# A change to a kernel

A Trainium2 kernel in raw Bass. Each change is traced through the code before it is run; then its result is given, and at the end why.

## The inputs

The reference program's inputs, by name, type and shape:

~~~text
L0_attn_u: float32 [2, 1024, 128]
L0_attn_in_proj_w: float32 [776, 128]
L0_attn_conv1d_w: float32 [512, 1, 7]
L0_attn_conv1d_b: float32 [512]
L0_attn_dt_bias: float32 [4]
L0_attn_A_log: float32 [4]
L0_attn_D_w: float32 [4, 256]
L0_attn_D_b: float32 [4]
L0_attn_rms_w: float32 [256]
L0_attn_outproj_w: float32 [128, 256]
L0_ffn_ln1_w: float32 [4, 128]
L0_ffn_ln2_w: float32 [4, 128]
L0_ffn_wq: float32 [4, 128, 1024]
L0_ffn_wk: float32 [4, 128, 256]
L0_ffn_wv: float32 [4, 128, 256]
L0_ffn_wo: float32 [4, 1024, 128]
L0_ffn_wr: float32 [4, 128, 8]
L0_ffn_wg: float32 [4, 8, 128, 256]
L0_ffn_wu: float32 [4, 8, 128, 256]
L0_ffn_wd: float32 [4, 8, 256, 128]
~~~

## The kernel

This version passes the check below. Parts that the changes do not touch are left out, as marked.

~~~python
from contextlib import ExitStack
import numpy as np
import concourse.bass as bass
from concourse import mybir
F32 = mybir.dt.float32
F32R = mybir.dt.float32r
BF16 = mybir.dt.bfloat16
U32 = mybir.dt.uint32
ALU = mybir.AluOpType
ACT = mybir.ActivationFunctionType
AX = mybir.AxisListType
P = 128
BATCH, SEQ, DM = 2, 1024, 128
TOK = BATCH * SEQ
NT = TOK // P
TB = SEQ // P
CW = 512
NC4 = TOK // CW
SH, SP, SN = 4, 64, 64
DI = SH * SP
TAPS = 7
PAD = TAPS // 2
RMS_EPS = 1e-5
LAYERS, NH, NKV, HD, FF, NE = 4, 16, 4, 64, 256, 8
# ... lines 25 to 27 left out
WLAY = 2 + NE + NKV * HD
WEXP = 3 * FF
THETA, EPS = 10000.0, 1e-5
CLIP = 100.0
QT_ORDER = [3, 4, 2, 5, 1, 6, 0, 7]
UNITS = [(b, p, qt, hh) for b in range(BATCH) for p in range(REP // 2) for qt in QT_ORDER for hh in range(2)]
NU = len(UNITS)
# ... lines 35 to 37 left out
NCH = len(CHUNKS)
LAG_N, LAG_T, LAG_PV = 1, 3, 2
R_PROB, R_PT = 5, 4
ROPES = SEQ // CW * 3
# ... lines 42 to 48 stand in the diff
def chunk(u, part):
    n = CHUNK_OF.get((u % NU, part))
    return None if n is None else u // NU * NCH + n
def last_chunk(u):
# ... lines 53 to 56 left out
        return u - R_PROB
    return u - r - 1 - (NU - 1 - r) % R_PROB if u >= NU else None
def side(s, last):
    if s < 0 or s % NU not in SIDE:
# ... lines 61 to 67 stand in the diff
    return (it + item[2]) * 2 + (1 if item[0] == "b1" else 2)
def side_before(s, last):
    while s > 0:
        s -= 1
        if side(s, last):
            return side(s, last)
    return None
ARENA = 20480
GU = NC4 * 2
ITER_GU, ITER_Y = 2 * GU, 2 * NC4
# ... lines 78 to 83 stand in the diff
    return None if e is None or last and e == 2 else m // ITER_GU * 2 + e
def item_before(m):
    n = m - 1
    while n >= 0 and M_BANKS[n % ITER_GU] != M_BANKS[m % ITER_GU]:
        n -= 1
    return n
def build(nc, u_tok, u_feat, w_in, conv_w, w_scan_out, rope, w_attn, w_o, w_layer, w_expert, out):
    with ExitStack() as ctx:
        def sb(name, shape, dt=F32):
            return ctx.enter_context(nc.sbuf_tensor(name, shape, dt))
        def sem(name):
            return ctx.enter_context(nc.semaphore(name))
        x = sb("x", [P, NT, DM])
        x1 = sb("x1", [P, NT, DM])
        hT = sb("hT", [P, TOK])
# ... lines 99 to 104 left out
        h_hi = sb("h_hi", [P, TOK], F32R)
        h_lo = sb("h_lo", [P, TOK], F32R)
        wo = sb("wo", [P, 2, DM])
        wlay = sb("wlay", [P, WLAY])
        wexp = sb("wexp", [P, 2, WEXP])
        ident = sb("ident", [P, P])
# ... lines 111 to 113 left out
        ssq = sb("ssq", [P, NT])
        var = sb("var", [P, NT])
        rstd = sb("rstd", [P, NT])
        mean_var = sb("mean_var", [P, NT, 2])
        bn = sb("bn", [P, 2, 6])
        neg_half = sb("neg_half", [P, NT])
# ... lines 120 to 137 left out
        at = [0]
# ... lines 139 to 152 left out
        v_all = cut(NT, NKV * HD)
# ... lines 154 to 157 left out
        hn = o_t.rearrange("p a b -> p (a b)")[:, 0:TOK].rearrange("p (t d) -> p t d", d=DM)
# ... lines 159 to 169 left out
        flat = proj.rearrange("p a b -> p (a b)")
# ... lines 171 to 207 left out
        ps_s = ctx.enter_context(nc.psum_tensor("ps_s", [P, 2, 2 * CW], F32))
        ps_t = ctx.enter_context(nc.psum_tensor("ps_t", [P, 2, CW], F32))
        ps_o = ctx.enter_context(nc.psum_tensor("ps_o", [P, 2, CW], F32))
        def bank(i):
            if i < 4:
                return ps_s[:, i // 2, (i % 2) * CW:(i % 2 + 1) * CW]
            return (ps_t if i < 6 else ps_o)[:, i % 2, :]
# ... lines 215 to 220 left out
        s_wl = sem("s_wl")
# ... lines 222 to 244 left out
        s_pow = sem("s_pow")
        s_var = sem("s_var")
# ... lines 247 to 253 left out
        s_qlo = sem("s_qlo")
        s_ghi = sem("s_ghi")
        s_glo = sem("s_glo")
        s_hh = sem("s_hh")
        s_hl = sem("s_hl")
        s_hn = sem("s_hn")
        s_nt = sem("s_nt")
        s_ht = sem("s_ht")
        s_vn = sem("s_vn")
        s_v = sem("s_v")
        s_ve = sem("s_ve")
# ... lines 265 to 267 left out
        s_qc = sem("s_qc")
        s_rp = sem("s_rp")
# ... lines 270 to 282 left out
        s_xa = sem("s_xa")
        s_rt = sem("s_rt")
        s_rmax = sem("s_rmax")
        s_alone = sem("s_alone")
        s_clip = sem("s_clip")
        s_rv = sem("s_rv")
# ... lines 289 to 293 left out
        s_ya = sem("s_ya")
# ... lines 295 to 297 left out
            c, b, d = v // 4, v // 2 % 2, v % 2
            return c, b, d, b * TB + (c if d == 0 else TB - 1 - c)
        def rotated(engine, i, n, src):
            c, m = i // 3, n ^ 1
# ... lines 302 to 307 stand in the diff
        @block.sync
        def _(sp):
            sp.dma_start(wsm[:, :], w_in).then_inc(s_in, 16)
            sp.dma_start(hT[:, :], u_feat).then_inc(s_in, 16)
# ... lines 312 to 316 left out
            sp.dma_start(wlay[:, :], w_layer[0]).then_inc(s_wl, 16)
            sp.dma_start(wo[:, :, :], w_o[0]).then_inc(s_wo, 16)
# ... lines 319 to 322 left out
            with sp.Fori(0, LAYERS) as layer:
                with sp.Fori(0, NKV) as g:
                    it = layer * NKV + g
                    sp.wait_ge(s_qlo, it + 1)
                    sp.dma_start(wqkv[:, :], w_attn[it + 1]).then_inc(s_wa, 16)
                    sp.wait_ge(s_ow, it * NC4 + NC4)
                    sp.dma_start(wo[:, :, :], w_o[it + 1]).then_inc(s_wo, 16)
                sp.wait_ge(s_rt, layer + 1)
                sp.dma_start(wlay[:, :], w_layer[layer + 1]).then_inc(s_wl, 16)
                with sp.Fori(0, NE // 2) as e2:
                    it = layer * (NE // 2) + e2
                    for q in range(2):
                        sp.wait_ge(s_dn, it * ITER_Y + (q + 1) * NC4)
# ... lines 336 to 339 left out
            sp.wait_ge(s_out, 16 * NC4)
            sp.wait_ge(s_wa, 16 * (LAYERS * NKV + 1))
            sp.wait_ge(s_wo, 16 * (LAYERS * NKV + 1))
            sp.wait_ge(s_wl, 16 * (LAYERS + 1))
            for q in range(2):
                sp.wait_ge(s_we[q], 16 * (LAYERS * NE // 2 + 1))
        @block.gpsimd
        def _(pool):
# ... lines 348 to 388 left out
            for v in range(NV):
# ... lines 390 to 392 left out
                pool.tensor_tensor(
                    a_u[:, v % 2], tri[:, 2 + d, :].unsqueeze(1).to_broadcast([P, SH, P]),
                    a_dt[:, t, d * SH:(d + 1) * SH].unsqueeze(2).to_broadcast([P, SH, P]), ALU.mult)\
                    .then_inc(s_au, 1)
                if v >= 2:
                    pool.wait_ge(s_y, v - 1)
                pool.tensor_tensor(
                    xw[:, v % 2, :].rearrange("p (h e) -> p h e", h=SH),
# ... lines 401 to 415 stand in the diff
                        pool.wait_ge(s_rs, half * ROPES + i)
                    blocks = 2 if shared else 4
                    for n in range(blocks):
                        if n:
                            pool.wait_ge(s_rp, (half * ROPES + i) * 4 + n * 4 // blocks)
                        rotated(pool, i, n, q_sb[:, i % 2, :]).then_inc(s_rp, 4 // blocks)
                    pool.wait_ge(s_rp, (half * ROPES + i) * 4 + 4)
                    pool.wait_ge(s_rc, half * ROPES + i + 1)
                    pool.tensor_tensor(ra[:, i % 2, :], ra[:, i % 2, :], rb[:, i % 2, :], ALU.add)\
                        .then_inc(s_rs, 1)
                def group_v(it, g, b):
                    half = slice(b * TB, (b + 1) * TB)
                    pool.sem_inc(s_alone, 1)
                    pool.tensor_copy(v_g[:, half, :], v_all[:, half, bass.ts(g, HD)]).then_inc(s_vg, 1)
                    pool.wait_ge(s_vg, it * 2 + b + 1)
                    pool.sem_inc(s_alone, 1)
                def group(it, g, last):
                    for i in range(ROPES):
                        item(it * 2 + 1, i)
                    pool.wait_ge(s_pv, it * NPAIR + 1)
                    group_v(it, g, 1)
                    if not last:
                        for i in range(ROPES):
                            item(it * 2 + 2, i)
# ... lines 440 to 445 stand in the diff
                group_v(layer * NKV, 0, 0)
# ... lines 447 to 454 stand in the diff
                for j in range(4):
                    for c in range(2):
                        i = (b * 4 + j) * 2 + c
                        act.wait_ge(s_pj, i + 1)
                        if b == 1 and c == 0:
                            act.wait_ge(s_conv, j + 1)
                        act.activation(proj[:, j, PAD + c * CW:PAD + (c + 1) * CW], bank(i % 8), ACT.Copy)\
                            .then_inc(s_pje, 1)
                for j in range(4):
                    act.wait_ge(s_conv, b * 4 + j + 1)
                    dst = xbT[:, j, b * SEQ:(b + 1) * SEQ] if j < 3 else c_pad[:, b, 1:SEQ + 1]
                    act.activation(dst, dst, ACT.Silu).then_inc(s_silu, 1)
            for t in range(NT):
                act.wait_ge(s_tr, t + 1)
                act.activation(xb[:, t, :], bank(t % 4)[:, 0:DI + P], ACT.Copy).then_inc(s_tre, 1)
            act.activation(exp_a[:, :], hc[:, 8:16], ACT.Exp).then_inc(s_as, 1)
            act.wait_ge(s_vs, 3)
            act.activation(dt_e[:, :, :], dt_u[:, :, :], ACT.Exp, scale=-1.0).then_inc(s_as, 1)
# ... lines 473 to 491 left out
            for i in range(NT // 2):
                act.wait_ge(s_z, i + 1)
                act.activation(xb[:, 2 * i:2 * i + 2, 0:DI],
                               bank(i % 4).rearrange("p (t d) -> p t d", t=2), ACT.Silu).then_inc(s_zs, 1)
            for i in range(NT // 2):
                act.wait_ge(s_unt, i + 1)
                src = bank(4 + i % 2).rearrange("p (t j n) -> p j t n", t=2, j=2)
                for j in range(2):
                    ins = act.activation(
# ... lines 501 to 513 stand in the diff
            def expert_high(it, e):
                act.wait_ge(s_we[e % 2], (it + e // 2 + 1) * 16)
                act.activation(wg_hi[:, e % 2, :], wexp[:, e % 2, 0:2 * FF], ACT.Copy).then_inc(s_ghi, 1)
# ... lines 517 to 523 stand in the diff
                        act.wait_ge(s_rs, half * ROPES + i - 1)
                    act.activation(q_sb[:, i % 2, :], src, ACT.Copy).then_inc(s_qc, 1)
                def high(b, half, i):
                    c, what = i // 3, i % 3
                    cols = slice(b * SEQ + c * CW, b * SEQ + (c + 1) * CW)
                    act.wait_ge(s_rs, half * ROPES + i + 1)
                    if what == 0:
                        act.activation(k_hi[:, cols], ra[:, i % 2, :], ACT.Copy).then_inc(s_hi, 1)
                    else:
                        h = 2 * (what - 1)
                        act.activation(qs[0:HD, h, cols], ra[0:HD, i % 2, :], ACT.Copy, scale=HD ** -0.5)
                        act.activation(qs[HD:P, h + 1, cols], ra[HD:P, i % 2, :], ACT.Copy,
                                       scale=HD ** -0.5).then_inc(s_hi, 1)
                def steps(it, s0, s1, last=False):
                    for s in range(s0, s1):
                        j2 = s - 1 - LAG_T - LAG_PV
                        if j2 >= 0 and j2 % 2 == 0 and not (last and j2 >= NU):
# ... lines 541 to 544 left out
                            act.activation(o_t[:, p, col:col + P], ps_o[:, 0, j % 4 * P:(j % 4 + 1) * P],
                                           ACT.Copy).then_inc(s_oe, 1)
                        u = s - LAG_T
                        if u >= 0 and not (last and u >= NU):
                            for part in range(2 if chunk(u, 1) else 1):
# ... lines 550 to 554 left out
                                act.activation(prob_t[:, u % R_PT, k0:k1, :],
                                               ps_t[:, n % 2, 0:(k1 - k0) * P].rearrange("p (k n) -> p k n", n=P),
                                               ACT.Copy).then_inc(s_ev, 1)
                        if not (last and s >= NU):
                            act.wait_ge(s_m, it * NU + s + 1)
                            if buffer_before(s) is not None:
# ... lines 561 to 563 left out
                            act.activation(prob[:, u % R_PROB, 0:w], ps_s[:, s % 2, 0:w], ACT.Exp,
                                           bias=negmax[:, u:u + 1], accum_out=rowsum[:, u:u + 1])\
                                .then_inc(s_e, 1)
                        if s == SPLIT:
# ... lines 568 to 595 stand in the diff
                        if last and m >= ITER_GU:
                            continue
                        act.wait_ge(s_gu, it * ITER_GU + m + 1)
                        if m >= 2:
# ... lines 600 to 604 left out
                items(layer * (NE // 2), 0, HEAD_M)
# ... lines 606 to 609 left out
        def _(dve):
            vs = [0]
            def step(ins):
                vs[0] += 1
                ins.then_inc(s_vs, 1)
                dve.wait_ge(s_vs, vs[0])
# ... lines 616 to 618 left out
            for b in range(BATCH):
                for j in range(4):
                    dve.wait_ge(s_pje, (b * 4 + j) * 2 + 2)
                    dst = xbT[:, j, b * SEQ:(b + 1) * SEQ] if j < 3 else c_pad[:, b, 1:SEQ + 1]
                    dve.tensor_scalar(dst, proj[:, j, 0:SEQ], cw[:, j, 0:1], cb[:, j:j + 1], ALU.mult, ALU.add)\
                        .then_inc(s_vn, 1)
                    for k in range(1, TAPS):
                        cstep[0] += 1
                        dve.wait_ge(s_vn, cstep[0])
                        ins = dve.scalar_tensor_tensor(out=dst, in0=proj[:, j, k:k + SEQ], scalar=cw[:, j, k:k + 1],
                                                       in1=dst, op0=ALU.mult, op1=ALU.add)
                        ins.then_inc(s_vn if k < TAPS - 1 else s_conv, 1)
            N_CONV = cstep[0]
            dve.wait_ge(s_dd, 1)
            dve.tensor_tensor(d_t[:, :, :], bank(7)[:, 0:NT * SH].rearrange("p (t h) -> p t h", h=SH),
                              hc[:, 16:20].unsqueeze(1).to_broadcast([P, NT, SH]), ALU.add).then_inc(s_coef, 1)
# ... lines 635 to 662 left out
            dve.tensor_tensor(exp_w[:, :, :], exp_w[:, :, :], dt_s[:, :, :], ALU.mult).then_inc(s_coef, 1)
            def combine(v):
# ... lines 665 to 668 left out
                if c > 0:
# ... lines 670 to 683 left out
                    dve.tensor_tensor(y[:, t, :], y[:, t, :], tmp[:, :], ALU.add).then_inc(s_yr, 1)
# ... lines 685 to 690 left out
            for v in range(NV + 1):
                if v < NV:
# ... lines 693 to 696 left out
                    for h in range(SH):
                        ins = dve.scalar_tensor_tensor(
                            out=mix[:, v % 2, h, :], in0=dec[:, v % 2, h, :],
                            scalar=dt_s[:, t, d * SH + h:d * SH + h + 1], in1=bank(2 + v % 2)[:, 0:P],
                            op0=ALU.mult, op1=ALU.mult)
# ... lines 702 to 717 stand in the diff
                dve.scalar_tensor_tensor(out=y[:, t, :], in0=y[:, t, :], scalar=rstd[:, t:t + 1],
                                         in1=xb[:, t, 0:DI], op0=ALU.mult, op1=ALU.mult).then_inc(s_un, 1)
            for c in range(NC4):
                dve.wait_ge(s_so, c + 1)
                if c == 0:
                    dve.wait_ge(s_u, 48)
                ins = dve.tensor_tensor(x[:, 4 * c:4 * c + 4, :], bank(c).rearrange("p (t d) -> p t d", t=4),
                                        x[:, 4 * c:4 * c + 4, :], ALU.add)
            ins.then_inc(s_x, 1)
            dve.wait_ge(s_x, 1)
            def moments(chain):
# ... lines 729 to 732 left out
                dve.tensor_scalar(var[:, :], mean_var[:, :, 1], EPS, None, ALU.add).then_inc(s_var, 1)
            moments(step)
            dve.wait_ge(s_pow, 2)
            for t in range(NT):
                ins = dve.tensor_scalar(x[:, t, :], x[:, t, :], mean_var[:, t, 0:1], rstd[:, t:t + 1],
                                        ALU.subtract, ALU.mult)
            ins.then_inc(s_x, 1)
            dve.wait_ge(s_x, 2)
            def qk_low(it):
                dve.wait_ge(s_qhi, it + 1)
                dve.tensor_tensor(wqk_lo[:, :], wqkv[:, :], wqk_hi[:, :].bitcast(F32), ALU.subtract)\
                    .then_inc(s_qlo, 1)
            def expert_low(it, e):
# ... lines 746 to 773 stand in the diff
                    dve.wait_ge(s_qc, half * ROPES + i + 1)
                    if i >= 2:
                        dve.wait_ge(s_lo, half * ROPES + i - 1)
                    ins = dve.tensor_tensor(ra[:, i % 2, :], src, cos_t[:, c * CW:(c + 1) * CW], ALU.mult)
                    if shared:
                        for n in range(2, 4):
                            ins = rotated(dve, i, n, src)
                    ins.then_inc(s_rc, 1)
                def low(b, half, i):
                    c, what = i // 3, i % 3
                    cols = slice(b * SEQ + c * CW, b * SEQ + (c + 1) * CW)
                    dve.wait_ge(s_hi, half * ROPES + i + 1)
                    if what == 0:
                        dve.tensor_tensor(k_lo[:, cols], ra[:, i % 2, :], k_hi[:, cols].bitcast(F32),
                                          ALU.subtract).then_inc(s_lo, 1)
                    else:
                        h = 2 * (what - 1)
                        dve.scalar_tensor_tensor(
                            out=qs[HD:P, h, cols], in0=ra[0:HD, i % 2, :], scalar=HD ** -0.5,
                            in1=qs[0:HD, h, cols].bitcast(F32), op0=ALU.mult, op1=ALU.subtract)
                        dve.scalar_tensor_tensor(
                            out=qs[0:HD, h + 1, cols], in0=ra[HD:P, i % 2, :], scalar=HD ** -0.5,
                            in1=qs[HD:P, h + 1, cols].bitcast(F32), op0=ALU.mult, op1=ALU.subtract)\
                            .then_inc(s_lo, 1)
                def add_heads(it, c, src):
                    dve.wait_ge(s_ow, it * NC4 + c + 1)
                    dve.tensor_tensor(x[:, 4 * c:4 * c + 4, :], src.rearrange("p (t d) -> p t d", t=4),
                                      x[:, 4 * c:4 * c + 4, :], ALU.add).then_inc(s_xa, 1)
                def steps(it, s0, s1, last=False):
                    for s in range(s0, s1):
# ... lines 804 to 810 left out
                        if u >= 0 and not (last and u >= NU):
# ... lines 812 to 815 left out
                            ap = prob[:, c % R_PROB, 0:(UNITS[c][2] + 1) * P]
                            dve.tensor_scalar(ap, ap, rrow[:, c:c + 1], None, ALU.mult).then_inc(s_p, 1)
                        got = side(s - 1, last)
# ... lines 819 to 852 stand in the diff
                dve.wait_ge(s_rmax, layer + 1)
                rstep(dve.tensor_tensor(pe_[:, :, :], logits, r1[:, :].unsqueeze(2).to_broadcast([P, NT, NE]),
                                        ALU.subtract))
                dve.wait_ge(s_re, layer + 1)
                rstep(dve.tensor_reduce(r2[:, :], pe_[:, :, :], AX.X, ALU.add))
                rstep(dve.reciprocal(r2[:, :], r2[:, :]))
                rstep(dve.tensor_tensor(pr[:, :, :], pe_[:, :, :], r2[:, :].unsqueeze(2).to_broadcast([P, NT, NE]),
                                        ALU.mult), alone=True)
# ... lines 861 to 865 left out
                rstep(ins)
                rstep(dve.tensor_copy(topif[:, :, :], topi[:, :, :]))
                rstep(dve.tensor_tensor(r1[:, :], top[:, :, 0], top[:, :, 1], ALU.add))
                rstep(dve.reciprocal(r1[:, :], r1[:, :]))
                rstep(dve.tensor_tensor(wtop[:, :, :], top[:, :, 0:2], r1[:, :].unsqueeze(2).to_broadcast([P, NT, 2]),
                                        ALU.mult))
                iob = iota8[:, :].unsqueeze(1).to_broadcast([P, NT, NE])
                dve.tensor_tensor(comb[:, :, :], iob, topif[:, :, 0:1].to_broadcast([P, NT, NE]), ALU.is_equal)
                rstep(dve.tensor_tensor(pr[:, :, :], iob, topif[:, :, 1:2].to_broadcast([P, NT, NE]), ALU.is_equal))
# ... lines 875 to 881 stand in the diff
                            c, fh = m // 2, m % 2
                            dve.wait_ge(s_sg, it * ITER_GU + m + 1)
                            if c >= 2:
                                dve.wait_ge(s_dn, it * ITER_Y + c - 1)
                            dve.tensor_tensor(a_t[:, c % 2, fh, :], sg[:, m % 2, :],
                                              bank(2 * M_BANKS[m % ITER_GU] + 1), ALU.mult).then_inc(s_a, 1)
                            e = split_at(m, last)
                            if e:
                                expert_low(it, e)
                        if m % 2 == 1 and m >= 3:
                            yi = (m - 3) // 2
                            e = e2 * 2 + yi // NC4
                            dve.wait_ge(s_dn, it * ITER_Y + yi + 1)
                            for t4 in range(4):
                                t = yi % NC4 * 4 + t4
                                ins = dve.scalar_tensor_tensor(
# ... lines 898 to 915 stand in the diff
                if t % 4 == 3:
                    ins.then_inc(s_fin, 1)
        @block.tensor
        def _(pe):
# ... lines 920 to 1002 left out
            for c in range(NC4):
                pe.wait_ge(s_une, 2 * c + 2)
                for t4 in range(4):
                    t = 4 * c + t4
                    for j in range(2):
                        ins = pe.matmul(bank(c)[:, t4 * P:(t4 + 1) * P], unT[:, j, t * P:(t + 1) * P], wout[:, j, :],
                                        start=(j == 0), stop=(j == 1))
                ins.then_inc(s_so, 1)
            pe.wait_ge(s_x, 1)
            def split_product(dst, w_hi, w_lo, cols):
# ... lines 1013 to 1026 stand in the diff
                    split_product(dst, wqk_hi[:, col:col + P], wqk_lo[:, col:col + P],
                                  slice(b * SEQ + c * CW, b * SEQ + (c + 1) * CW)).then_inc(s_qk, 1)
                def heads_out(it, c, dst):
                    for t4 in range(4):
                        t = 4 * c + t4
                        for p in range(2):
                            ins = pe.matmul(dst[:, t4 * P:(t4 + 1) * P], o_t[:, p, t * P:(t + 1) * P],
                                            wo[:, p, :], start=(p == 0), stop=(p == 1))
                    ins.then_inc(s_ow, 1)
                def steps(it, s0, s1, last=False):
                    for s in range(s0, s1):
                        if not (last and s >= NU):
                            b, p, qt, hh = UNITS[s % NU]
                            if s % (NU // 2) == 0:
                                pe.wait_ge(s_lo, (it * 2 + s // (NU // 2)) * ROPES + ROPES)
# ... lines 1042 to 1045 left out
                            for k0 in range(0, nk, 4):
                                n = max(min(nk - k0, 4), 2) * P
                                dst = ps_s[:, s % 2, k0 * P:k0 * P + n]
# ... lines 1049 to 1068 left out
                        if j2 >= 0 and j2 % 2 == 0 and not (last and j2 >= NU):
# ... lines 1070 to 1076 left out
                            for kt in range(qt + 1):
                                for hh in range(2):
                                    ins = pe.matmul(
                                        ps_o[hh * HD:(hh + 1) * HD, 0, j % 4 * P:(j % 4 + 1) * P],
                                        v_g[:, b * TB + kt, :], prob_t[:, (j2 + hh) % R_PT, kt, :],
                                        start=(kt == 0), stop=(kt == qt))
                            ins.then_inc(s_pv, 1)
                        got = side(s, last)
                        if got:
                            kind, k, o = got
# ... lines 1087 to 1092 stand in the diff
                                project(k, 1, ps_o[:, 1, :])
                            if kind == "b0":
# ... lines 1095 to 1124 stand in the diff
                pe.wait_ge(s_ve, layer * (NT // 2) + NT // 2)
                pe.wait_ge(s_qc, layer * NKV * 2 * ROPES + ROPES)
                steps(layer * NKV, 0, HEAD)
# ... lines 1128 to 1140 stand in the diff
                            e, c, fh, r = m // GU, m // 2 % NC4, m % 2, M_BANKS[m % ITER_GU]
                            if m % GU == 0:
# ... lines 1143 to 1156 stand in the diff
                            for t4 in range(4):
                                for fh in range(2):
                                    ins = pe.matmul(ps_o[:, yi % 2, t4 * P:(t4 + 1) * P],
                                                    a_t[:, yi % 2, fh, t4 * P:(t4 + 1) * P],
# ... lines 1161 to 1168 stand in the diff
                items(layer * (NE // 2) + NE // 2 - 1, HEAD_M, LAST_M, last=True)
                pe.wait_ge(s_ya, (layer + 1) * (NE // 2) * ITER_Y)
def layouts(a):
    def tokens(v):
        return np.ascontiguousarray(v.reshape(NT, P, DM).transpose(1, 0, 2))
    u = a["L0_attn_u"].reshape(TOK, DM)
    w = a["L0_attn_in_proj_w"]
    z, xs = w[:DI], w[DI:2 * DI]
    bc = w[2 * DI:2 * DI + 4 * SN]
    dt = w[2 * DI + 4 * SN:]
# ... lines 1179 to 1220 left out
~~~

## The check

Each version is built for the chip and then run in the instruction-level simulator with its race detector on. The run must end, and the outputs must be finite and agree with the reference within bounds. A version can fail by a data race, a semaphore race, a deadlock, NaN or inf, wrong values, a read of memory that it has not written, or a refusal by the build. The simulator fills memory that was never written with NaN and refuses most reads of bytes that still belong to an earlier tile. The race detector takes semaphore waits and drains, with what follows from them, as order. Queue order serves between TensorE's matmuls and transposes, except in the row-tile case below; on another engine it does not order a compute instruction's write after an earlier compute instruction's read, whatever the distance. It also counts as data races, when nothing orders them, two engines on one PSUM bank and 32-partition quadrant, reads included; two matmuls from different row tiles of one tiling mode into one bank and quadrant; and two Pool instructions in which different Q7 cores both read or both write the same 16 partitions, the cores being counted from each operand's start partition. A wait on an engine's compute instruction covers its earlier compute instructions. Most reads of SBUF or PSUM bytes last written under another tensor's name are refused, padding included.

## Change 1, to the kernel above

~~~diff
--- before.py
+++ after.py
@@ -42,7 +42,10 @@
 ROT = HD // 2
 SIDE = {s: ("b1", k) for k, s in enumerate([1, 5, 11, 15, 19, 23])}
 SIDE |= {28 + 4 * k: ("b0", k) for k in range(ROPES)}
-SIDE |= {51: ("wo", 0), 53: ("wo", 1), 7: ("wo", 2), 9: ("wo", 3)}
+SIDE |= {42: ("wo", 0), 46: ("wo", 1), 7: ("wo", 2), 9: ("wo", 3)}
+SIDE |= {52: ("tr", 0), 55: ("tr", 1)}
+NORM_STEPS = {45: ("clip", 0), 48: ("clip", 1), 50: ("scale", 0), 53: ("scale", 1), 54: ("low", 0), 57: ("low", 1),
+              NU + 9: ("clip", 2), NU + 11: ("clip", 3)}
 SPLIT = 25
 LAG_COS, LAG_HI, LAG_LO = 2, 6, 7
 HEAD = 12
@@ -61,7 +64,7 @@
         return None
     kind, k = SIDE[s % NU]
     owner = s // NU - (kind == "wo" and k >= 2)
-    if owner < 0 or last and (owner == 1 or kind == "b0"):
+    if owner < 0 or last and (owner == 1 or kind == "b0") or kind == "tr" and not last:
         return None
     return kind, k, owner
 def half_of(it, item):
@@ -78,6 +81,7 @@
 HEAD_M = 6
 LAST_M = ITER_GU + 2
 SPLIT_M = {4: 1, 12: 2}
+ROUTER_M = 1
 M_BANKS = [m % 3 for m in range(ITER_GU - 1)] + [1]
 def split_at(m, last):
     e = SPLIT_M.get(m % ITER_GU)
@@ -302,6 +306,8 @@
             to, fr = slice(n * ROT, (n + 1) * ROT), slice(m * ROT, (m + 1) * ROT)
             return engine.tensor_tensor(rb[to, i % 2, :], src[fr, :], sin_t[fr, c * CW:(c + 1) * CW], ALU.mult)
         NV = 4 * TB
+        N_VAR = 2
+        N_RV = 13
         def c_cols(t, d):
             b, lo = t // TB, t % TB * P
             return c_pad[d * SN:(d + 1) * SN, b, lo + 2 * d:lo + 2 * d + P]
@@ -401,15 +407,18 @@
                     xb[:, t, 0:DI].rearrange("p (h e) -> p h e", h=SH),
                     exp_w[:, t, d * SH:(d + 1) * SH].unsqueeze(2).to_broadcast([P, SH, SP]), ALU.mult)\
                     .then_inc(s_xw, 1)
-            def root(n):
+            def root(n, tiles=slice(0, NT)):
                 pool.wait_ge(s_var, n)
-                pool.tensor_tensor(rstd[:, :], var[:, :], neg_half[:, :], ALU.pow).then_inc(s_pow, 1)
+                pool.tensor_tensor(rstd[:, tiles], var[:, tiles], neg_half[:, tiles], ALU.pow).then_inc(s_pow, 1)
+            def norm_roots(n):
+                for c in range(NC4):
+                    root(N_VAR + n * NC4 + c + 1, slice(4 * c, 4 * c + 4))
             root(1)
             root(2)
             pool.wait_ge(s_x, 2)
             pool.tensor_copy(x1[:, :, :], x[:, :, :]).then_inc(s_x1, 1)
+            norm_roots(0)
             with pool.Fori(0, LAYERS) as layer:
-                root(layer * 2 + 3)
                 def item(half, i, shared=False):
                     pool.wait_ge(s_qc, half * ROPES + i + 1)
                     if i >= 1:
@@ -440,6 +449,7 @@
                             if i == 2:
                                 pool.wait_ge(s_pv, it * NPAIR + NPAIR // 2)
                                 group_v(it + 1, g + 1, 0)
+                pool.wait_ge(s_pow, N_VAR + (layer * 2 + 1) * NC4)
                 for i in range(ROPES):
                     item(layer * NKV * 2, i, shared=True)
                 pool.wait_ge(s_ve, layer * (NT // 2) + NT // 2)
@@ -447,8 +457,9 @@
                 with pool.Fori(0, NKV - 1) as g:
                     group(layer * NKV + g, g, False)
                 group(layer * NKV + NKV - 1, NKV - 1, True)
-                root(layer * 2 + 4)
-            root(2 * LAYERS + 3)
+                norm_roots(layer * 2 + 1)
+                norm_roots(layer * 2 + 2)
+            root(N_VAR + (2 * LAYERS + 1) * NC4 + 1)
         @block.scalar
         def _(act):
             for b in range(BATCH):
@@ -501,13 +512,11 @@
                         unT[:, j, i * 2 * P:(i + 1) * 2 * P].rearrange("p (t n) -> p t n", t=2),
                         src[:, j], ACT.Copy, scale=rmsw[:, j:j + 1])
                 ins.then_inc(s_une, 1)
-            def norm_out(n, w):
-                for c in range(NC4):
-                    act.wait_ge(s_nt, n * NC4 + c + 1)
-                    act.activation(hT[:, c * CW:(c + 1) * CW], bank(c), ACT.Copy, scale=wlay[:, w:w + 1])\
-                        .then_inc(s_ht, 1)
-                    act.activation(h_hi[:, c * CW:(c + 1) * CW], bank(c), ACT.Copy, scale=wlay[:, w:w + 1])\
-                        .then_inc(s_hh, 1)
+            def norm_out(n, w, c, src):
+                act.wait_ge(s_nt, n * NC4 + c + 1)
+                for to, done in ((hT, s_ht), (h_hi, s_hh)):
+                    act.activation(to[:, c * CW:(c + 1) * CW], src, ACT.Copy, scale=wlay[:, w:w + 1])\
+                        .then_inc(done, 1)
             def qk_high(it):
                 act.wait_ge(s_wa, it * 16 + 16)
                 act.activation(wqk_hi[:, :], wqkv[:, :], ACT.Copy).then_inc(s_qhi, 1)
@@ -517,7 +526,6 @@
             qk_high(0)
             with act.Fori(0, LAYERS) as layer:
                 act.wait_ge(s_wl, layer * 16 + 16)
-                norm_out(layer * 2, 0)
                 def copy_q(half, i, src):
                     act.wait_ge(s_qk, half * ROPES + i + 1)
                     if i >= 2:
@@ -568,28 +576,36 @@
                             act.wait_ge(s_qk, (it * 2 + 2) * ROPES)
                             qk_high(it + 1)
                         got = side(s - 1, last)
-                        if got and got[0] != "wo":
+                        if got and got[0] == "tr":
+                            norm_out(layer * 2 + 1, 1, got[1], ps_o[:, 1, :])
+                        if got and got[0] in ("b0", "b1"):
                             copy_q(half_of(it, got), got[1], ps_o[:, 1, :])
                         got = side(s - LAG_HI, last)
-                        if got and got[0] != "wo":
+                        if got and got[0] in ("b0", "b1"):
                             high(got[0] == "b1", half_of(it, got), got[1])
-                for i in range(NT // 2):
-                    if i < ROPES:
+                def copy_v(v):
+                    act.wait_ge(s_v, layer * (NT // 2) + v + 1)
+                    act.activation(v_all[:, 2 * v:2 * v + 2, :],
+                                   bank(v % 4).rearrange("p (t n) -> p t n", t=2), ACT.Copy).then_inc(s_ve, 1)
+                for what in "n0 n1 c0 c1 n2 h0 n3 c2 h1 v0 c3 h2 v1 v2 c4 h3 v3 c5 h4 v4 v5 v6 h5 v7".split():
+                    i = int(what[1])
+                    if what[0] == "n":
+                        norm_out(layer * 2, 0, i, bank(i))
+                    if what[0] == "c":
                         copy_q(layer * NKV * 2, i, bank(4 + i % 4))
-                    if i >= 1 and i - 1 < ROPES:
-                        high(0, layer * NKV * 2, i - 1)
-                    act.wait_ge(s_v, layer * (NT // 2) + i + 1)
-                    act.activation(v_all[:, 2 * i:2 * i + 2, :],
-                                   bank(i % 4).rearrange("p (t n) -> p t n", t=2), ACT.Copy)\
-                        .then_inc(s_ve, 1)
+                    if what[0] == "h":
+                        high(0, layer * NKV * 2, i)
+                    if what[0] == "v":
+                        copy_v(i)
                 steps(layer * NKV, 0, HEAD)
                 with act.Fori(0, NKV - 1) as g:
                     steps(layer * NKV + g, HEAD, NU + HEAD)
                 steps(layer * NKV + NKV - 1, HEAD, NU + HEAD, last=True)
                 act.wait_ge(s_s, (layer + 1) * NKV * NU)
                 expert_high(layer * (NE // 2), 0)
-                norm_out(layer * 2 + 1, 1)
-                act.wait_ge(s_rv, layer * 14 + 2)
+                for c in range(2, NC4):
+                    norm_out(layer * 2 + 1, 1, c, bank(2 + c))
+                act.wait_ge(s_rv, layer * N_RV + 1)
                 act.activation(pe_[:, :, :], pe_[:, :, :], ACT.Exp).then_inc(s_re, 1)
                 def items(it, m0, m1, last=False):
                     for m in range(m0, m1):
@@ -702,16 +718,12 @@
                     ins.then_inc(s_mix, 1)
                 if v >= 1:
                     combine(v - 1)
-            def squares(src, width, chain):
-                for t in range(NT):
-                    ins = dve.tensor_tensor_reduce(out=sq_for(width, t), in0=src[:, t, :], in1=src[:, t, :], scale=1.0,
-                                                   scalar=0.0, op0=ALU.mult, op1=ALU.add,
-                                                   accum_out=ssq[:, t:t + 1])
-                chain(ins)
-                dve.tensor_scalar(var[:, :], ssq[:, :], 1.0 / width, EPS, ALU.mult, ALU.add).then_inc(s_var, 1)
-            def sq_for(width, t):
-                return hn[:, t, :] if width == DM else flat[:, t * DI:(t + 1) * DI]
-            squares(y, DI, step)
+            for t in range(NT):
+                ins = dve.tensor_tensor_reduce(out=flat[:, t * DI:(t + 1) * DI], in0=y[:, t, :], in1=y[:, t, :],
+                                               scale=1.0, scalar=0.0, op0=ALU.mult, op1=ALU.add,
+                                               accum_out=ssq[:, t:t + 1])
+            step(ins)
+            dve.tensor_scalar(var[:, :], ssq[:, :], 1.0 / DI, RMS_EPS, ALU.mult, ALU.add).then_inc(s_var, 1)
             dve.wait_ge(s_pow, 1)
             for t in range(NT):
                 dve.wait_ge(s_zs, t // 2 + 1)
@@ -746,28 +758,32 @@
                 dve.wait_ge(s_ghi, it * 2 + e + 1)
                 dve.tensor_tensor(wg_lo[:, e % 2, :], wexp[:, e % 2, 0:2 * FF], wg_hi[:, e % 2, :].bitcast(F32),
                                   ALU.subtract).then_inc(s_glo, 1)
-            def h_low(n):
-                for c in range(NC4):
-                    cols = slice(c * CW, (c + 1) * CW)
-                    dve.wait_ge(s_hh, n * NC4 + c + 1)
-                    dve.tensor_tensor(h_lo[:, cols], hT[:, cols], h_hi[:, cols].bitcast(F32), ALU.subtract)\
-                        .then_inc(s_hl, 1)
+            def norm_low(n, c):
+                cols = slice(c * CW, (c + 1) * CW)
+                dve.wait_ge(s_hh, n * NC4 + c + 1)
+                dve.tensor_tensor(h_lo[:, cols], hT[:, cols], h_hi[:, cols].bitcast(F32), ALU.subtract)\
+                    .then_inc(s_hl, 1)
             qk_low(0)
-            def norm(n, between=None):
-                def chain(ins):
-                    ins.then_inc(s_vn, 1)
-                    dve.wait_ge(s_vn, N_CONV + n + 1)
-                squares(x, DM, chain)
-                if between:
-                    between()
-                dve.wait_ge(s_pow, n + 3)
-                for t in range(NT):
+            def norm_squares(n, c, clip=True):
+                tiles = slice(4 * c, 4 * c + 4)
+                if clip:
+                    dve.tensor_scalar(x[:, tiles, :], x[:, tiles, :], -CLIP, CLIP, ALU.max, ALU.min)\
+                        .then_inc(s_clip, 1)
+                    dve.wait_ge(s_clip, (n - 1) * NC4 + c + 1)
+                for t in range(4 * c, 4 * c + 4):
+                    ins = dve.tensor_tensor_reduce(out=hn[:, t, :], in0=x[:, t, :], in1=x[:, t, :], scale=1.0,
+                                                   scalar=0.0, op0=ALU.mult, op1=ALU.add, accum_out=ssq[:, t:t + 1])
+                ins.then_inc(s_vn, 1)
+                dve.wait_ge(s_vn, N_CONV + n * NC4 + c + 1)
+                dve.tensor_scalar(var[:, tiles], ssq[:, tiles], 1.0 / DM, EPS, ALU.mult, ALU.add).then_inc(s_var, 1)
+            def norm_scale(n, c):
+                dve.wait_ge(s_pow, N_VAR + n * NC4 + c + 1)
+                for t in range(4 * c, 4 * c + 4):
                     ins = dve.tensor_scalar(hn[:, t, :], x[:, t, :], rstd[:, t:t + 1], None, ALU.mult)
-                    if t % 4 == 3:
-                        ins.then_inc(s_hn, 1)
+                ins.then_inc(s_hn, 1)
+            for c in range(NC4):
+                norm_squares(0, c, clip=False)
             with dve.Fori(0, LAYERS) as layer:
-                norm(layer * 2)
-                h_low(layer * 2)
                 def multiply(half, i, shared=False):
                     c = i // 3
                     src = q_sb[:, i % 2, :]
@@ -819,34 +835,47 @@
                         if got and got[0] == "wo":
                             add_heads(it + got[2], got[1], ps_o[:, 1, :])
                         got = side(s - LAG_COS, last)
-                        if got and got[0] != "wo":
+                        if got and got[0] in ("b0", "b1"):
                             multiply(half_of(it, got), got[1])
                         got = side(s - LAG_LO, last)
-                        if got and got[0] != "wo":
+                        if got and got[0] in ("b0", "b1"):
                             low(got[0] == "b1", half_of(it, got), got[1])
+                        kind, c = NORM_STEPS.get(s, (None, 0)) if last else (None, 0)
+                        if kind == "clip":
+                            dve.wait_ge(s_xa, it * NC4 + c + 1)
+                            norm_squares(layer * 2 + 1, c)
+                        if kind == "scale":
+                            norm_scale(layer * 2 + 1, c)
+                        if kind == "low":
+                            norm_low(layer * 2 + 1, c)
                         if s == SPLIT:
                             qk_low(it + 1)
-                for i in range(ROPES + 1):
-                    if i < ROPES:
+                for what in "s0 n0 s1 n1 m0 s2 m1 s3 l0 m2 l1 n2 m3 l2 n3 m4 l3 m5 l4 l5".split():
+                    i = int(what[1])
+                    if what[0] == "s":
+                        norm_scale(layer * 2, i)
+                    if what[0] == "n":
+                        norm_low(layer * 2, i)
+                    if what[0] == "m":
                         multiply(layer * NKV * 2, i, shared=True)
-                    if i >= 1:
-                        low(0, layer * NKV * 2, i - 1)
+                    if what[0] == "l":
+                        low(0, layer * NKV * 2, i)
                 steps(layer * NKV, 0, HEAD)
                 with dve.Fori(0, NKV - 1) as g:
                     steps(layer * NKV + g, HEAD, NU + HEAD)
                 steps(layer * NKV + NKV - 1, HEAD, NU + HEAD, last=True)
-                dve.wait_ge(s_xa, (layer + 1) * NKV * NC4)
-                xf = x[:, :, :].rearrange("p t d -> p (t d)")
+                expert_low(layer * (NE // 2), 0)
+                for c in range(2, NC4):
+                    norm_scale(layer * 2 + 1, c)
+                for c in range(2, NC4):
+                    norm_low(layer * 2 + 1, c)
                 rv = [0]
                 def rstep(ins, alone=False):
                     rv[0] += 1
                     ins.then_inc(s_rv, 1)
-                    dve.wait_ge(s_rv, layer * 14 + rv[0])
+                    dve.wait_ge(s_rv, layer * N_RV + rv[0])
                     if alone:
                         dve.sem_inc(s_alone, 1)
-                rstep(dve.tensor_scalar(xf, xf, -CLIP, CLIP, ALU.max, ALU.min))
-                norm(layer * 2 + 1, lambda: expert_low(layer * (NE // 2), 0))
-                h_low(layer * 2 + 1)
                 logits = ps_o[:, 0, 0:NT * NE].rearrange("p (t e) -> p t e", e=NE)
                 dve.wait_ge(s_rt, layer + 1)
                 dve.tensor_reduce(r1[:, :], logits, AX.X, ALU.max).then_inc(s_rmax, 1)
@@ -875,7 +904,7 @@
                 dve.tensor_tensor(comb[:, :, :], comb[:, :, :], wtop[:, :, 0:1].to_broadcast([P, NT, NE]), ALU.mult)
                 rstep(dve.tensor_tensor(pr[:, :, :], pr[:, :, :], wtop[:, :, 1:2].to_broadcast([P, NT, NE]), ALU.mult))
                 dve.tensor_tensor(comb[:, :, :], comb[:, :, :], pr[:, :, :], ALU.add).then_inc(s_rv, 1)
-                assert rv[0] + 1 == 14
+                assert rv[0] + 1 == N_RV
                 def items(it, e2, m0, m1, last=False):
                     for m in range(m0, m1):
                         if not (last and m >= ITER_GU):
@@ -898,18 +927,19 @@
                                     out=x[:, t, :], in0=ps_o[:, yi % 2, t4 * P:(t4 + 1) * P],
                                     scalar=comb[:, t, bass.ds(e, 1)], in1=x[:, t, :], op0=ALU.mult, op1=ALU.add)
                             ins.then_inc(s_ya, 1)
-                dve.wait_ge(s_rv, layer * 14 + 14)
+                            if last and yi >= NC4:
+                                dve.wait_ge(s_ya, it * ITER_Y + yi + 1)
+                                norm_squares(layer * 2 + 2, yi - NC4)
+                dve.wait_ge(s_rv, layer * N_RV + N_RV)
                 items(layer * (NE // 2), 0, 0, HEAD_M)
                 with dve.Fori(0, NE // 2 - 1) as e2:
                     items(layer * (NE // 2) + e2, e2, HEAD_M, HEAD_M + ITER_GU)
                 items(layer * (NE // 2) + NE // 2 - 1, NE // 2 - 1, HEAD_M, LAST_M, last=True)
-                dve.wait_ge(s_ya, (layer + 1) * (NE // 2) * ITER_Y)
-                dve.tensor_scalar(xf, xf, -CLIP, CLIP, ALU.max, ALU.min).then_inc(s_clip, 1)
-                dve.wait_ge(s_clip, layer + 1)
             dve.wait_ge(s_x1, 1)
+            dve.wait_ge(s_pow, N_VAR + (2 * LAYERS + 1) * NC4)
             step(dve.tensor_tensor(x[:, :, :], x[:, :, :], x1[:, :, :], ALU.add))
             moments(step)
-            dve.wait_ge(s_pow, 2 * LAYERS + 3)
+            dve.wait_ge(s_pow, N_VAR + (2 * LAYERS + 1) * NC4 + 1)
             for t in range(NT):
                 ins = dve.tensor_scalar(x[:, t, :], x[:, t, :], mean_var[:, t, 0:1], rstd[:, t:t + 1],
                                         ALU.subtract, ALU.mult)
@@ -1013,14 +1043,12 @@
                 pe.matmul(dst, w_hi, h_hi[:, cols], start=True, stop=False)
                 pe.matmul(dst, w_hi, h_lo[:, cols], start=False, stop=False)
                 return pe.matmul(dst, w_lo, h_hi[:, cols], start=False, stop=True)
-            def norm_t(n):
-                for c in range(NC4):
-                    pe.wait_ge(s_hn, n * NC4 + c + 1)
-                    for t4 in range(4):
-                        ins = pe.transpose(bank(c)[:, t4 * P:(t4 + 1) * P], hn[:, 4 * c + t4, :], ident[:, :])
-                    ins.then_inc(s_nt, 1)
+            def norm_t(n, c, dst):
+                pe.wait_ge(s_hn, n * NC4 + c + 1)
+                for t4 in range(4):
+                    ins = pe.transpose(dst[:, t4 * P:(t4 + 1) * P], hn[:, 4 * c + t4, :], ident[:, :])
+                ins.then_inc(s_nt, 1)
             with pe.Fori(0, LAYERS) as layer:
-                norm_t(layer * 2)
                 def project(i, b, dst):
                     c, what = i // 3, i % 3
                     col = QW if what == 0 else (what - 1) * P
@@ -1087,6 +1115,8 @@
                             before = side_before(s, last)
                             if before and before[0] == "wo":
                                 pe.wait_ge(s_xa, (it + before[2]) * NC4 + before[1] + 1)
+                            elif before and before[0] == "tr":
+                                pe.wait_ge(s_hh, (layer * 2 + 1) * NC4 + before[1] + 1)
                             elif before:
                                 pe.wait_ge(s_qc, half_of(it, before) * ROPES + before[1] + 1)
                             if kind == "b1":
@@ -1095,30 +1125,34 @@
                                 if k == 0:
                                     pe.wait_ge(s_qlo, it + o + 2)
                                 project(k, 0, ps_o[:, 1, :])
+                            if kind == "tr":
+                                norm_t(layer * 2 + 1, k, ps_o[:, 1, :])
                             if kind == "wo":
                                 if k == 0:
                                     pe.wait_ge(s_wo, (it + o) * 16 + 16)
                                 if k % 2 == 0:
                                     pe.wait_ge(s_oe, (it + o) * NPAIR + (k // 2 + 1) * NPAIR // 2)
                                 heads_out(it + o, k, ps_o[:, 1, :])
-                pe.wait_ge(s_qlo, layer * NKV + 1)
-                pe.wait_ge(s_wl, layer * 16 + 16)
-                for i in range(4 + NT // 2):
-                    k = {0: 0, 1: 1, 2: 2, 3: 3, 6: 4, 8: 5}.get(i)
-                    if k is not None:
-                        pe.wait_ge(s_hl, layer * 2 * NC4 + k // 3 + 1)
-                        if k >= 4:
-                            pe.wait_ge(s_qc, layer * NKV * 2 * ROPES + k - 3)
-                        project(k, 0, bank(4 + k % 4))
-                    if i >= 4:
-                        v = i - 4
-                        pe.wait_ge(s_ht, layer * 2 * NC4 + v // 2 + 1)
-                        pe.wait_ge(s_hh, layer * 2 * NC4 + max(v // 2, min(v, 3)) + 1)
-                        if v >= 4:
-                            pe.wait_ge(s_ve, layer * (NT // 2) + v - 3)
+                for what in "n0 n1 p0 p1 p2 n2 n3 p3 v0 v1 p4 v2 p5 v3 v4 v5 v6 v7".split():
+                    i = int(what[1])
+                    if what[0] == "n":
+                        norm_t(layer * 2, i, bank(i))
+                    if what[0] == "p":
+                        if i == 0:
+                            pe.wait_ge(s_qlo, layer * NKV + 1)
+                        pe.wait_ge(s_hl, layer * 2 * NC4 + i // 3 + 1)
+                        if i >= 4:
+                            pe.wait_ge(s_qc, layer * NKV * 2 * ROPES + i - 3)
+                        project(i, 0, bank(4 + i % 4))
+                    if what[0] == "v":
+                        if i == 0:
+                            pe.wait_ge(s_wl, layer * 16 + 16)
+                        pe.wait_ge(s_hh, layer * 2 * NC4 + max(i // 2, min(i, 3)) + 1)
+                        if i >= 4:
+                            pe.wait_ge(s_ve, layer * (NT // 2) + i - 3)
                         for k in range(2):
-                            t = 2 * v + k
-                            ins = pe.matmul(bank(v % 4)[:, k * 256:(k + 1) * 256], hT[:, t * P:(t + 1) * P],
+                            t = 2 * i + k
+                            ins = pe.matmul(bank(i % 4)[:, k * 256:(k + 1) * 256], hT[:, t * P:(t + 1) * P],
                                             wlay[:, 2 + NE:WLAY], start=True, stop=True)
                         ins.then_inc(s_v, 1)
                 pe.wait_ge(s_hl, (layer * 2 + 1) * NC4)
@@ -1128,13 +1162,14 @@
                 with pe.Fori(0, NKV - 1) as g:
                     steps(layer * NKV + g, HEAD, NU + HEAD)
                 steps(layer * NKV + NKV - 1, HEAD, NU + HEAD, last=True)
-                pe.wait_ge(s_xa, (layer + 1) * NKV * NC4)
-                norm_t(layer * 2 + 1)
-                for t in range(NT):
-                    pe.wait_ge(s_hh, layer * 2 * NC4 + NC4 + t // 4 + 1)
-                    ins = pe.matmul(ps_o[:, 0, t * NE:(t + 1) * NE], hT[:, t * P:(t + 1) * P], wlay[:, 2:2 + NE],
-                                    start=True, stop=True)
-                ins.then_inc(s_rt, 1)
+                for c in range(2, NC4):
+                    norm_t(layer * 2 + 1, c, bank(2 + c))
+                def router():
+                    for t in range(NT):
+                        pe.wait_ge(s_hh, layer * 2 * NC4 + NC4 + t // 4 + 1)
+                        ins = pe.matmul(ps_o[:, 0, t * NE:(t + 1) * NE], hT[:, t * P:(t + 1) * P],
+                                        wlay[:, 2:2 + NE], start=True, stop=True)
+                    ins.then_inc(s_rt, 1)
                 def items(it, m0, m1, last=False):
                     for m in range(m0, m1):
                         if not (last and m >= ITER_GU):
@@ -1143,14 +1178,22 @@
                                 pe.wait_ge(s_glo, it * 2 + e + 1)
                             if item_before(m) >= 0:
                                 pe.wait_ge(s_a, it * ITER_GU + item_before(m) + 1)
+                            if m < GU and m % 2 == 0:
+                                pe.wait_ge(s_hl, (layer * 2 + 1) * NC4 + c + 1)
+                            if m == ROUTER_M + 1:
+                                pe.wait_ge(s_hh, (layer * 2 + 2) * NC4)
                             for k in range(2):
                                 f = slice(k * FF + fh * P, k * FF + (fh + 1) * P)
                                 ins = split_product(bank(2 * r + k), wg_hi[:, e % 2, f], wg_lo[:, e % 2, f],
                                                     slice(c * CW, (c + 1) * CW))
                             ins.then_inc(s_gu, 1)
+                            if m == ROUTER_M:
+                                router()
                         if m % 2 == 1 and m >= 3:
                             yi = (m - 3) // 2
                             e = yi // NC4
+                            if yi == 0:
+                                pe.wait_ge(s_rv, layer * N_RV + 1)
                             pe.wait_ge(s_a, it * ITER_GU + 2 * yi + 2)
                             if yi >= 2:
                                 pe.wait_ge(s_ya, it * ITER_Y + yi - 1)
@@ -1161,8 +1204,6 @@
                                                     wexp[:, e % 2, 2 * FF + fh * P:2 * FF + (fh + 1) * P],
                                                     start=(fh == 0), stop=(fh == 1))
                             ins.then_inc(s_dn, 1)
-                pe.wait_ge(s_rv, layer * 14 + 2)
-                pe.wait_ge(s_hl, (layer * 2 + 2) * NC4)
                 items(layer * (NE // 2), 0, HEAD_M)
                 with pe.Fori(0, NE // 2 - 1) as e2:
                     items(layer * (NE // 2) + e2, HEAD_M, HEAD_M + ITER_GU)
~~~

### Trace

1. Hunks in order.
- SIDE: wo 0/1 move to steps 42/46; "tr" is added at 52/55; NORM_STEPS is new.
- side(): "tr" exists only in the last group. ROUTER_M, N_VAR=2 and N_RV=13 (was 14) are new.
- Pool: root takes a tile slice; norm_roots does 4 chunks (var, rstd, s_var, s_pow).
- Act: norm_out per chunk (hT, h_hi, s_nt/s_ht/s_hh); the layer head becomes a word list.
- DVE: norm_squares, norm_scale and norm_low per chunk (x, hn, ssq, var, s_vn, s_clip, s_hn, s_hl); the norm enters attention steps and the expert tail.
- PE: norm_t per chunk into ps_o[:,1], banks 4/5 or 0-3; router follows item m=1; several whole-norm waits go.

2. Do the counters match? s_var and s_pow reach 2 before the norms. Norm n, chunk c makes N_VAR+4n+c+1 on DVE, and the root waits exactly that. Norms 0..2L give 2+4(2L+1), and the final root waits one more. Pool order is norm 0, then 2·layer+1, 2·layer+2, matching DVE order. The new Pool wait is 6 at layer 0 and 14 at layer 1, both already produced. s_clip: n=1 gives 1..4, n=2 gives 5..8, as `(n - 1) * NC4 + c + 1`. s_vn: the convolutions give 8·6=48=N_CONV, then one per chunk. The clip rstep is gone, so the subtraction is rv 1; Act and PE wait `layer * N_RV + 1`. The counts agree.

3. Are var, ssq and rstd overwritten too soon? For norm n+1 chunk c, DVE has passed s_pow for norm n in norm_scale, so Pool's var read is done. Pool rewrites rstd after s_var, which covers DVE's earlier rstd reads. DVE's ssq read is finished, since s_pow follows s_var. After the last norm, `dve.wait_ge(s_pow, N_VAR + (2 * LAYERS + 1) * NC4)` precedes moments.

4. hn is the first TOK words of o_t, that is o_t[:,0,:] for an assumed [P,2,TOK] shape. At s=45 norm_squares writes o_t columns 0-511 while attention runs. Does heads_out still need them? It waits s_xa it·4+1; add_heads(0), at DVE s=43, waited s_ow, so PE's read ended. Batch-0 pairs end at j2=30 (Act s=36), and wo 0 waits s_oe 16. Chunk 1: PE s=46, add s=47, clip s=48. Chunks 2/3: PE at 71/73, adds at 72/74, clips at 73/75, inside NU+HEAD=76. Batch-1 output columns do not touch tiles 0-7. Disjoint or ordered throughout.

5. Bank 7 (ps_o[:,1]). In the last group b0 is absent, so 42 follows b1 at 23 (s_qc), 46 follows 42 (s_xa), 52 follows 46 (s_xa), 55 follows tr 0 (s_hh 1), and 71 follows tr 1 (s_hh 2). norm_out reads the bank twice and s_hh belongs to the second read. In other groups 42 and 46 sit between b0 steps 40, 44 and 48, each with its predecessor's wait; 65 falls back to 48. Every hand-over has a wait.

6. Do chunks 0/1 of hT, h_hi and h_lo have readers at 53-57? Only b1 projects in the last group, on columns 1024 on, and its last is s=23. Act's write follows s_nt, which covers older PE reads; h_lo follows s_hh. The older norm_low read of hT is covered by PE's wait on s_hl for four chunks.

7. Deadlock in steps? DVE 45 → Pool root → DVE 50 → PE 52 → Act 53 → DVE 54. Act 53 needs s_m through step 53 only, produced by DVE at 53. DVE 53 → PE 55 → Act 56 → DVE 57 is the same. Pool reaches norm_roots once group_v passes s_pv it·NPAIR+1, early. No cycle in the printed lines.

8. Layer head, run by hand. DVE s0, PE n0, Act n0, DVE n0, s1, PE n1, Act n1, DVE n1. PE p0-p2 need s_hl 1; Act c0; DVE m0, s2; PE n2; Act c1, n2; DVE m1, s3; Act h0 needs Pool item 0, which needs m0. PE n3, p3; Act n3; DVE l0. Act c2 needs s_rs 1; DVE m2 needs s_lo 1. Middle: Act h2 needs m2, done before DVE l2. Tail: Act c5 needs s_rs 4 (m3); m5 needs l3, which needs h3; h4 needs m4; v4 needs s_ve 1 and s_hh 4. It ends. The dropped s_ht wait is covered because s_hh is on a later Act instruction.

9. Banks in the head: v reuses banks 0-3 only after s_hh max(i//2, min(i,3))+1; v4 on wait s_ve; p4 and p5 reuse banks 4 and 5 after s_qc 1 and 2. Entry from the previous layer is behind the full s_ya wait.

10. After attention, norm_t chunks 2/3 use banks 4/5. Earlier ps_t readers are Act copies into prob_t; the last PV matmul needs those copies, though its wait line is left out. Item m=2 (r=2) writes banks 4/5 after `s_hh, (layer * 2 + 2) * NC4`. Items 0/1 use banks 0-3, whose exp preceded the transposes of prob.

11. Router writes bank 6 after m=1. Act's o reads are behind s_oe 32, awaited at wo 2. All four s_hh are awaited inside the router. Down product yi=0 overwrites the logits only after s_rv 1; yi=1 overwrites bank 7 after add_heads(3), which precedes DVE's chunk-2 norm_scale and so s_hn. Act exp needs s_rv 1, DVE needs s_rt, and router needs neither sg nor a_t. m=3 needs s_a, produced after the router chain. No cycle. s_hl waits at m=0,2,4,6 replace the block wait; the wlay reload waits s_rt, after norm_out's s_hh.

12. Expert tail: for yi 4..7, DVE waits its own s_ya, then clips chunk yi-4. All expert additions to that chunk are done, since this is the last pair. The next addition to x comes after norm_scale reads, whose hn passes PE, Act and s_hh. Pool's read of x for the x1 copy precedes its norm roots, so s_pow covers it.

13. Does hn overlap a_t or sg in the arena? This is new: hn is written while expert items still run, where earlier it was written after them. The cut lines are left out, so this cannot be closed by print; nothing printed shows an overlap.

14. Forecast: no fault followed from the printed lines. The riskiest access is norm_squares writing hn over o_t during the last group; `dve.wait_ge(s_xa, it * NC4 + c + 1)` closes it. The residue is the arena placement in step 13, which would show as a data race. A pass is expected.

Verdict before the run: it passes the check (chance of passing: 77 in 100).

### Result

The version passed the check.

## Why change 1 passed

A near version failed with a data race:

~~~text
RaceCondition: Serialization hazard (Pool instruction with Q7 core 2 reading SBUF partitions 32-47 then Pool instruction with Q7 core 0 reading SBUF partitions 32-47): the earlier instruction is Pool instruction #113 and engine Pool is only synchronized with Pool instructions through #111 when the current instruction issues; two Q7 cores both reading, or both writing, the same 16 SBUF partitions at the same time can corrupt data and hang the Pool engine (seen on trn2 hardware). Make the Pool engine wait for the earlier instruction's completion before it issues the current one.
Earlier instruction:
[cut]
~~~

From that version to this one:

~~~diff
--- before.py
+++ after.py
@@ -450,4 +450,5 @@
                                 pool.wait_ge(s_pv, it * NPAIR + NPAIR // 2)
                                 group_v(it + 1, g + 1, 0)
+                pool.wait_ge(s_pow, N_VAR + (layer * 2 + 1) * NC4)
                 for i in range(ROPES):
                     item(layer * NKV * 2, i, shared=True)
~~~

The weak spot is on Pool, where the last `root` of a norm meets the first `rotated` of `item(layer * NKV * 2, 0, shared=True)`. Each root reads `var[:, tiles]` from partition 0, so core 2 reads partitions 32-47. With `n` = 0, `rotated` has `m` = 1 and reads `src[fr, :]` from partition 32, so core 0 reads 32-47. The check forbids that overlap without an order.

`item` waits for `s_qc`. On the scalar engine `c0` follows `n0 n1`, so that wait reaches back through `s_nt` and `s_hn` to the root of chunk 1 only. The message fits: synchronized through #111, open at #113. These are likely the roots of chunks 1 and 3; the second instruction, cut from the message, is likely item 0's `rotated`.

`pool.wait_ge(s_pow, N_VAR + (layer * 2 + 1) * NC4)` asks for 6 in layer 0 and 14 in layer 1, the fourth root's increment. The roots need only `s_var`, whose squares come earlier, so the wait closes no cycle.

Before the change one root served all tiles, and `s_qc` came after a `norm_out` that needed it.

The rule comes from the check and the message. The Trainium skill's GPSIMD page says consecutive Pool instructions are no barrier between cores.

On a chip. No chip run of this version is shown, and a pass in the simulator leaves that open.

The trace in hindsight. The forecast was right. Steps 3 to 12 carried it by finding an order for each buffer and bank. The deciding Pool overlap was never examined. Step 2 is false where it says of 6 and 14 "both already produced": those roots are issued earlier, but they increment on completion, and in the near run no wait covered #113, likely the root of chunk 3. Step 8 ran item 0 without that wait. The other counts recompute: `N_CONV` 48, `s_clip` 1..4 and 5..8, clips at 45, 48, 73 and 75 before 76. Steps 4, 10 and 13 leaned on left-out lines: the shape of `o_t`, the `prob_t` wait and the arena cuts. The pass settles, for the simulator, step 13's doubt.

To carry over. When a Pool instruction over all partitions is split into chunks and a later Pool instruction starts at another partition, check which chunk the later one's waits really reach; a cross-engine wait may cover only the early chunks.
